# A change to a kernel

A Trainium2 kernel in raw Bass. Each change is traced through the code before it is run; then its result is given, and at the end why.

## The inputs

From the reference program:

~~~python
kernel_name = 'mk_adaln_d1_jaxref_r8_2eb056'
~~~

The reference program's inputs, by name, type and shape:

~~~text
L0_attn_x: float32 [2, 1024, 128]
L0_attn_W_dq: float32 [128, 32]
L0_attn_W_uq: float32 [32, 128]
L0_attn_W_dkv: float32 [128, 32]
L0_attn_W_uk: float32 [32, 128]
L0_attn_W_uv: float32 [32, 128]
L0_attn_W_o: float32 [128, 128]
L0_ffn_Wr1: float32 [128, 32]
L0_ffn_br1: float32 [32]
L0_ffn_Wr2: float32 [32, 8]
L0_ffn_br2: float32 [8]
L0_ffn_Ws1: float32 [128, 512]
L0_ffn_bs1: float32 [512]
L0_ffn_Ws2: float32 [512, 128]
L0_ffn_bs2: float32 [128]
L0_ffn_We1: float32 [8, 128, 512]
L0_ffn_be1: float32 [8, 512]
L0_ffn_We2: float32 [8, 512, 128]
L0_ffn_be2: float32 [8, 128]
L0_c: float32 [2, 128]
L0_wmod: float32 [128, 768]
~~~

## The kernel

This version passes the check below. Parts that the changes do not touch are left out, as marked.

~~~python
from contextlib import ExitStack
import concourse.bass as bass
from concourse import mybir
ALU = mybir.AluOpType
ACT = mybir.ActivationFunctionType
AX_X = mybir.AxisListType.X
F32 = mybir.dt.float32
BF16 = mybir.dt.bfloat16
U32 = mybir.dt.uint32
I32 = mybir.dt.int32
P = 128
LOWEST = -3.0e38
ONES2 = 1.0019378662109375
EPS = 1e-5
HQ = 4
DK = 8
VW = 32
NEG_ROW = 96
CROSS = 72
HALF = 512
QW = HQ * HALF
NBUF = 5
# ... lines 23 to 41 left out
MAXU = max_units()
SCORE = score_units()
NM = len(MAXU)
NU = len(SCORE)
GROUPS = [(c, j) for c in range(2) for j in range(4 * c + 4)]
NG = len(GROUPS)
LAST_MAX = [max(k for k, m in enumerate(MAXU) if m[0] == c) for c in range(2)]
FIRST_SCORE = [min(k for k, u in enumerate(SCORE) if u[0] == c) for c in range(2)]
LAST_SCORE = [max(k for k, u in enumerate(SCORE) if u[0:2] == g) for g in GROUPS]
FIRST_OF = [min(k for k, u in enumerate(SCORE) if u[0:2] == g) for g in GROUPS]
LAST_GROUP = [max(k for k, g in enumerate(GROUPS) if g[0] == c) for c in range(2)]
AHEAD = 26
CATCH_UP = 14
SPLIT = 5
LAG = 3
OUT = 3
def attention_order(tasks):
# ... lines 59 to 63 left out
    def turn_due():
        for x in turns:
            x[0] -= 1
        while turns and turns[0][0] <= 0:
            order.append(("turn", *turns.pop(0)[1]))
    def next_max():
        turn_due()
        if maxes:
            t, k = maxes.pop(0)
            order.append(("max", t, k))
            if k in LAST_MAX:
                turns.append([SPLIT, (t, LAST_MAX.index(k))])
    for _ in range(AHEAD):
        next_max()
    for g in range(tasks * NU):
        order.append(("score", g // NU, g % NU))
        for _ in range(2 if g < CATCH_UP else 1):
            next_max()
        while group < tasks * NG and NU * (group // NG) + LAST_SCORE[group % NG] <= g - LAG:
            order.append(("weigh", group // NG, group % NG))
# ... lines 84 to 95 left out
def adaln_layer(nc, x, cT, wmod, wdqT, wdkvT, wuq, wuk, wuv, wo, wr1, br1, wr2, br2,
                ws1, ws2, bs2, we1, we2, be2, b1T, out):
    B, S, C = x.shape
    assert (B, S, C) == (2, 1024, 128)
    NT = B * S // P
    NE = we1.shape[0]
    FF = ws1.shape[1]
    NF = FF // P
    NQ = 16 // HQ
    T = B * NQ
    ORDER = attention_order(T)
    AUX = [x for x in ORDER if x[0] in ("max", "turn", "out")]
    PLACE = {x: a for a, x in enumerate(AUX)}
    RING = 3
    NLOAD = 21
    STEPS = 4
    FIRST_STEPS = 3
    TOK = B * S
    ROUTED = (2 * TOK + NE * (P - 1)) // P + 1
    ROWS = 8
    assert ROUTED % ROWS == 0
    FREE = 4
    with ExitStack() as ctx:
        def sb(name, shape, dt):
            return ctx.enter_context(nc.sbuf_tensor(name, shape, dt))
        def sem(name):
            return ctx.enter_context(nc.semaphore(name))
        sc = ctx.enter_context(nc.psum_tensor("sc", [P, RING, 512], F32))
        mx = ctx.enter_context(nc.psum_tensor("mx", [P, RING, 512], F32))
        oacc = ctx.enter_context(nc.psum_tensor("oacc", [P, 2, 512], F32))
        aux = mx[:, 1:3, :]
        bank = [sc[:, 0, :], sc[:, 1, :], sc[:, 2, :], mx[:, 0, :]]
        x_sb = sb("x_sb", [P, NT, C], F32)
        cT_sb = sb("cT_sb", [P, B], F32)
        cs = sb("cs", [P, B], F32)
        csB = sb("csB", [P, B, P], F32)
        wmod_sb = sb("wmod_sb", [P, 6 * C], F32)
        wd_sb = sb("wd_sb", [32, 2, C], F32)
        wu_sb = sb("wu_sb", [32, 3, C], F32)
        wo_sb = sb("wo_sb", [P, C], F32)
# ... lines 136 to 142 left out
        after = sb("after", [P, HQ, P], BF16)
        later = sb("later", [P, HQ, P], BF16)
        iota8 = sb("iota8", [P, NE], F32)
        wqkv = sb("wqkv", [P, 3, C], F32)
        modT = sb("modT", [P, 6, B], F32)
        scl = sb("scl", [P, 2, B], F32)
        gB = sb("gB", [P, 2, B, C], F32)
        wog = sb("wog", [P, B, C], F32)
# ... lines 151 to 156 left out
        hT = sb("hT", [P, NT * P], F32)
        parts = sb("parts", [P, 2, 3, NT * P], BF16)
        valt = sb("valt", [P, NT, C], F32)
        S3 = sb("S3", [P, 3, 2, HQ * S], BF16)
        vb = sb("vb", [P, 2, 8, HQ, VW], F32)
        pr = sb("pr", [P, NBUF, HQ, HALF], F32)
# ... lines 163 to 165 left out
        gsgn, gabs = (pr[:, 0, k, 0:2 * B * C].rearrange("p (k b c) -> p k b c", k=2, b=B) for k in range(2))
        neg3 = sb("neg3", [P, 2, 3, HQ * 4], BF16)
        negT = sb("negT", [3 * HQ * 4, 2, P], BF16)
        osb = sb("osb", [P, 2, 512], F32)
        r1 = osb
        rden = sb("rden", [P, 2, 4, HQ], F32)
        attn = sb("attn", [P, NT, C], F32)
        xn = attn
        aT = hT[:, 0:1024].rearrange("p (a n) -> p a n", a=2)
        sT = pr[:, 0:2, :, :]
        weights = S3[:, 0:2, :, :].rearrange("p s a n -> p (s a n)").bitcast(F32).rearrange("p (e n) -> p e n", e=NE)
        free = parts[:, :, :, :].rearrange("p a b n -> p (a b n)")
# ... lines 178 to 193 left out
        r1T = sb("r1T", [33, NT * P], F32)
# ... lines 195 to 219 left out
        before = spare[:, 0, 128:128 + NE * NE].rearrange("p (a e) -> p a e", e=NE)
# ... lines 221 to 230 left out
        bcur = sb("bcur", [P, FREE, NF], F32)
        sh_up = sb("sh_up", [P, FF], F32)
        sh_dn = sb("sh_dn", [P, NF, C], F32)
        kd = nc.dram_tensor("k_parts", [T, HQ, 3, DK, S], BF16, kind="Internal").ap()
        qd = nc.dram_tensor("q_parts", [T, HQ, 3, DK, S], BF16, kind="Internal").ap()
        hd = nc.dram_tensor("hidden_rows", [TOK, C], F32, kind="Internal").ap()
        yd = nc.dram_tensor("sorted_results", [ROUTED * P, C], F32, kind="Internal").ap()
        names = """x_in0 x_in1 w_in w2_in parts_out0 parts_out1 s_in0 s_in1 s_in2 negrow y_out y_done ew_in h2_out
            rows_in0 rows_in1 rows_in2 rows_in3 y_stored0 y_stored1 yk_in0 yk_in1 yk_in2 yk_in3
            chosen_ready prefix_ready rowmod_ready h2_ready onehot_ready tiled_ready numbered inv_sum
            inv_ready idx_ready te_ready xt_ready xt_done up_w down_w
            const_ready pad_ready chain_v chain_p chain_a cs_ready csb_ready comp_ready wqkv_ready mod_ready mod_done
            var_ready std_ready xn_ready xT_ready hT_ready qk_ready hi_ready r1_ready mid_ready lo_ready
            v_ready v_done aux_ready aux_free negm_ready neg3_ready score_ready exp_done
            vb_ready pv_done o_done at_ready at_done pj_ready x2_done var2_ready std2_ready
# ... lines 246 to 249 left out
        x_in = [s["x_in0"], s["x_in1"]]
        parts_out = [s["parts_out0"], s["parts_out1"]]
        s_in = [s[f"s_in{k}"] for k in range(3)]
        rows_in = [s[f"rows_in{k}"] for k in range(FREE)]
        y_stored = [s[f"y_stored{k}"] for k in range(2)]
        yk_in = [s[f"yk_in{k}"] for k in range(4)]
        block = ctx.enter_context(nc.Block())
        QK = [(b, kq, half) for b in range(B) for kq in range(2) for half in range(2)]
        qk_bank = [bank[2], bank[3], oacc[:, 1, :]]
        def place_of(t):
            return (t + 1) % 3, t // NQ, t % NQ
        @block.sync
        def _(sp):
            xv = x.rearrange("b (n p) c -> b p n c", p=P)
            sp.dma_start(x_sb[:, 0:8, :], xv[0]).then_inc(x_in[0], 16)
            sp.dma_start(x_sb[:, 8:16, :], xv[1]).then_inc(x_in[1], 16)
            for dst, src in ((wr1_sb[:, :], wr1), (br1_sb[:, :], br1), (wr2_sb[0:32, :], wr2),
                             (wr2_sb[32:33, :], br2), (be2_sb[0:NE, :], be2), (be2_sb[NE:NE + 1, :], bs2),
                             (b1_sb[:, :], b1T), (sh_up[:, :], ws1),
                             (sh_dn[:, :, :], ws2.rearrange("(f p) c -> p f c", p=P))):
                sp.dma_start(dst, src).then_inc(s["w2_in"], 16)
            def store_parts(b):
                for kq, dst in ((0, kd), (1, qd)):
                    for part in range(3):
                        done = 4 * b + 2 * kq + 2
                        sp.wait_ge((s["hi_ready"], s["mid_ready"], s["lo_ready"])[part], done)
                        sp.dma_start(
                            dst[NQ * b:NQ * b + NQ, :, part, :, :].rearrange("t h d n -> (t h) d n"),
                            parts[:, kq, part, b * S:(b + 1) * S]).then_inc(parts_out[b], 16)
            def load(t):
                r3, b, u = place_of(t)
                sp.wait_ge(parts_out[b], 96)
                if t >= 3:
                    sp.wait_ge(s["score_ready"], NU * (t - 2))
                kt = kd[NQ * b + u:NQ * b + u + 1].rearrange("t h a d n -> (t h) a d n")
                qt = qd[NQ * b + u:NQ * b + u + 1].rearrange("t h a d n -> (t h) a d n")
                for a in range(3):
                    sp.dma_start(S3[24 * a:24 * a + 24, r3, 0, :].rearrange("r (h n) -> r h n", h=HQ),
                                 kt.rearrange("h b d n -> (b d) h n")).then_inc(s_in[r3], 16)
                    for b3 in range(3):
                        r = 24 * a + 8 * b3
                        for c in range(2):
                            sp.dma_start(S3[r:r + 8, r3, 1, QW * c:QW * c + QW].rearrange("r (h n) -> r h n", h=HQ),
                                         qt[:, a, :, HALF * c:HALF * c + HALF].rearrange("h d n -> d h n")
                                         ).then_inc(s_in[r3], 16)
            def neg_rows(t, c):
                r3, _, _ = place_of(t)
                sp.wait_ge(s["aux_free"], PLACE["turn", t, c] + 1)
                sp.dma_start(S3[NEG_ROW:NEG_ROW + 3, r3, 1, QW * c:QW * c + QW].rearrange("r (s q) -> r s q", q=P),
                             negT[:, c, :]).then_inc(s["negrow"], 16)
            store_parts(0)
            sp.wait_ge(s["pad_ready"], 1)
            load(0)
            load(1)
            store_parts(1)
            load(2)
            for t in range(T):
                for c in range(2):
                    neg_rows(t, c)
                if t >= 1 and t + 2 < T:
                    load(t + 2)
            sp.wait_ge(s["score_ready"], NU * (T - 1))
            sp.dma_start(weights[:, :, 0:FF], we1.rearrange("e c f -> c e f")).then_inc(s["ew_in"], 16)
            for f in range(NF):
                sp.dma_start(weights[:, :, FF + C * f:FF + C * f + C],
                             we2.rearrange("e (f p) c -> f p e c", p=P)[f]).then_inc(s["ew_in"], 16)
            sp.wait_ge(s["h2_ready"], 1)
            sp.dma_start(hd.rearrange("(n p) c -> p n c", p=P), rows).then_inc(s["h2_out"], 16)
            G = ROWS // 2
# ... lines 319 to 330 left out
        def _(pool):
            link = [0]
            def chained(ins):
                link[0] += 1
                ins.then_inc(s["chain_p"], 1)
                pool.wait_ge(s["chain_p"], link[0])
# ... lines 337 to 339 left out
            pool.tensor_copy(identb[:, :], ident[:, :]).then_inc(s["const_ready"], 1)
# ... lines 341 to 344 left out
            pool.affine_select(out=later[:, :, :], in_=later[:, :, :], compare_op=ALU.is_ge, fill=LOWEST,
                               base=0, pattern=[[0, HQ], [-1, P]], channel_multiplier=1).then_inc(s["const_ready"], 1)
            pool.memset(mxp[:, :, :, :, :], LOWEST).then_inc(s["const_ready"], 1)
            pool.iota(iota8[:, :], pattern=[[1, NE]], base=0, channel_multiplier=0,
                      allow_small_or_imprecise_dtypes=True).then_inc(s["const_ready"], 1)
            for k in range(2):
                pool.sem_inc(y_stored[k], 1)
            pool.wait_ge(s["const_ready"], 5)
            for r3 in (1, 2, 0):
                chained(pool.memset(S3[64:128, r3, :, :].bitcast(F32), 0.0))
                ins = pool.memset(S3[NEG_ROW:NEG_ROW + 3, r3, 0, :].bitcast(F32), ONES2)
                if r3:
                    chained(ins)
            ins.then_inc(s["pad_ready"], 1)
            pool.memset(r1T[32:33, :], 1.0).then_inc(s["pad_ready"], 1)
            pool.wait_ge(s["pad_ready"], 2)
            for n, (b, kq, half) in enumerate(QK):
                cols = slice(b * S + 512 * half, b * S + 512 * half + 512)
                pool.wait_ge(s["mid_ready"], n + 1)
                pool.tensor_tensor(parts[:, kq, 2, cols], r1[:, n % 2, :], parts[:, kq, 1, cols],
                                   ALU.subtract).then_inc(s["lo_ready"], 1)
                if n == 3:
                    chained(pool.memset(vb[:, :, :, :, :], 0.0))
                    chained(pool.memset(vb[:, :, :, :, DK:DK + 1], 1.0))
            chained(pool.memset(wgt[:, :, NE:NE + 1], 1.0))
            chained(pool.memset(ones[:, :], 1.0))
            chained(pool.memset(chosen[:, 0:NE], 0.0))
# ... lines 372 to 427 left out
        @block.scalar
        def _(act):
            act.sem_inc(s["y_done"], 2)
            for dst, src in ((cT_sb[:, :], cT), (wmod_sb[:, :], wmod), (wd_sb[:, 0, :], wdqT), (wd_sb[:, 1, :], wdkvT),
                             (wu_sb[:, 0, :], wuq), (wu_sb[:, 1, :], wuk), (wu_sb[:, 2, :], wuv), (wo_sb[:, :], wo)):
                act.dma_start(dst, src).then_inc(s["w_in"], 16)
            act.wait_ge(s["w_in"], 128)
            act.activation(cs[:, :], cT_sb[:, :], ACT.Silu).then_inc(s["cs_ready"], 1)
            def root(b):
                act.wait_ge(s["var_ready"], b + 1)
                act.activation(std[:, 8 * b:8 * b + 8], var[:, 8 * b:8 * b + 8], ACT.Sqrt).then_inc(s["std_ready"], 1)
            def h_out(g):
                act.wait_ge(s["xT_ready"], g + 1)
                if g == 0:
                    act.wait_ge(s["mod_done"], 1)
                act.activation(hT[:, 512 * g:512 * g + 512], bank[g % 2], ACT.Identity,
                               bias=modT[:, 0, g // 2:g // 2 + 1],
                               scale=scl[:, 0, g // 2:g // 2 + 1]).then_inc(s["hT_ready"], 1)
            def hi(n):
                b, kq, half = QK[n]
                act.wait_ge(s["qk_ready"], n + 1)
                act.activation(parts[:, kq, 0, b * S + 512 * half:b * S + 512 * half + 512], qk_bank[n % 3],
                               ACT.Copy).then_inc(s["hi_ready"], 1)
            def mid(n):
                b, kq, half = QK[n]
                act.wait_ge(s["r1_ready"], n + 1)
                act.activation(parts[:, kq, 1, b * S + 512 * half:b * S + 512 * half + 512], r1[:, n % 2, :],
                               ACT.Copy).then_inc(s["mid_ready"], 1)
            def v_out(g):
                act.wait_ge(s["v_ready"], g + 1)
                act.activation(
                    valt[:, 4 * g:4 * g + 4, :], aux[:, g % 2, :].rearrange("p (n c) -> p n c", n=4),
                    ACT.Copy).then_inc(s["v_done"], 1)
            for b in range(B):
                root(b)
                h_out(2 * b)
                h_out(2 * b + 1)
                for k in range(4):
                    hi(4 * b + k)
                    if k:
                        mid(4 * b + k - 1)
                mid(4 * b + 3)
                v_out(2 * b)
                v_out(2 * b + 1)
            def exps(t, k):
                c, j, h, n, q0, w, _ = SCORE[k]
                g = NU * t + k
                group = NG * t + GROUPS.index((c, j))
                if h == 0 and group >= NBUF:
                    act.wait_ge(s["pv_done"], group - NBUF + 1)
                act.wait_ge(s["score_ready"], g + 1)
                src = sc[:, g % RING, 0:n * w].rearrange("p (h n) -> p h n", h=n)
                at = q0 - HALF * c
                act.activation(pr[:, group % NBUF, h:h + n, at:at + w], src, ACT.Exp,
                               scale=float(DK) ** -0.5).then_inc(s["exp_done"], 1)
            def o_out(t, c):
                act.wait_ge(s["pv_done"], NG * t + LAST_GROUP[c] + 1)
                if t >= 1:
                    act.wait_ge(s["aux_ready"], PLACE["out", t - 1, c] + 1)
                act.activation(osb[:, c, :], oacc[:, c, :], ACT.Copy).then_inc(s["o_done"], 1)
# ... lines 488 to 539 left out
            G = ROWS // 2
# ... lines 541 to 552 left out
        def _(dve):
            link = [0]
            def chained(ins):
                link[0] += 1
                ins.then_inc(s["chain_v"], 1)
                dve.wait_ge(s["chain_v"], link[0])
            def tile_stats(n):
                dve.bn_stats(stats[:, n, :], x_sb[:, n, :])
            def rstd(ns, wait):
                dve.wait_ge(*wait)
                chained(dve.reciprocal(rst[:, ns], std[:, ns]))
                chained(dve.tensor_tensor(nwt[:, ns], rst[:, ns], rst[:, ns], ALU.mult))
                chained(dve.tensor_tensor(nwt[:, ns], nwt[:, ns], var[:, ns], ALU.mult))
                chained(dve.tensor_scalar(nwt[:, ns], nwt[:, ns], -0.5, 1.5, ALU.mult, ALU.add))
                chained(dve.tensor_tensor(rst[:, ns], rst[:, ns], nwt[:, ns], ALU.mult))
            def aggregate(ns, done):
                ins = None
                for n in ns:
                    ins = dve.bn_stats(stats[:, n, :], x_sb[:, n, :])
                chained(ins)
                for n in ns:
                    ins = dve.bn_aggr(mv[:, n, :], stats[:, n, :])
                chained(ins)
                dve.tensor_scalar(var[:, ns[0]:ns[-1] + 1], mv[:, ns[0]:ns[-1] + 1, 1], EPS, None,
                                  ALU.add).then_inc(done, 1)
            def normalise(n, done):
                dve.tensor_scalar(xn[:, n, :], x_sb[:, n, :], mv[:, n, 0:1], rst[:, n:n + 1], ALU.subtract,
                                  ALU.mult).then_inc(done, 1)
            dve.wait_ge(x_in[0], 16)
            aggregate(list(range(8)), s["var_ready"])
            dve.wait_ge(s["cs_ready"], 1)
            for b in range(B):
                ins = dve.tensor_copy(csB[:, b, :], cs[:, b:b + 1].broadcast_to([P, P]))
            ins.then_inc(s["csb_ready"], 1)
            dve.wait_ge(s["comp_ready"], 1)
            dve.tensor_copy(wqkv[:, :, :], aux[:, 0, 0:384].rearrange("p (a c) -> p a c", a=3)).then_inc(s["wqkv_ready"], 1)
            rstd(slice(0, 8), (s["std_ready"], 1))
            for n in range(8):
                normalise(n, s["xn_ready"])
            dve.wait_ge(s["mod_ready"], 1)
            chained(dve.tensor_copy(modT[:, :, :], aux[:, 1, 0:12].rearrange("p (j b) -> p j b", b=B)))
            for k in range(2):
                ins = dve.tensor_scalar(scl[:, k, :], modT[:, 3 * k + 1, :], 1.0, None, ALU.add)
            ins.then_inc(s["mod_done"], 1)
            gps = oacc[:, 0, :].rearrange("p (k b c) -> p k b c", k=2, b=B)
            chained(dve.tensor_scalar(gsgn[:, :, :, :], gps, 0.0, 2.0, ALU.is_ge, ALU.mult))
            chained(dve.tensor_scalar(gsgn[:, :, :, :], gsgn[:, :, :, :], -1.0, None, ALU.add))
            chained(dve.tensor_tensor(gabs[:, :, :, :], gps, gsgn[:, :, :, :], ALU.mult))
            chained(dve.scalar_tensor_tensor(out=gB[:, :, :, :], in0=gabs[:, :, :, :], scalar=0.25,
                                             in1=gsgn[:, :, :, :], op0=ALU.max, op1=ALU.mult))
            for b in range(B):
                ins = dve.tensor_tensor(wog[:, b, :], wo_sb[:, :], gB[:, 0, b, :], ALU.mult)
            ins.then_inc(s["wog_ready"], 1)
            def residue(n):
                b, kq, half = QK[n]
                dve.wait_ge(s["hi_ready"], n + 1)
                if n >= 2:
                    dve.wait_ge(s["lo_ready"], n - 1)
                dve.tensor_tensor(r1[:, n % 2, :], qk_bank[n % 3],
                                  parts[:, kq, 0, b * S + 512 * half:b * S + 512 * half + 512],
                                  ALU.subtract).then_inc(s["r1_ready"], 1)
            for n in range(4):
                residue(n)
            dve.wait_ge(x_in[1], 16)
            aggregate(list(range(8, 16)), s["var_ready"])
            rstd(slice(8, 16), (s["std_ready"], 2))
            for n in range(8, 16):
                normalise(n, s["xn_ready"])
            for n in range(4, 8):
                residue(n)
            def max_unit(t, k, a):
                c, i, h, n, _, w, _, place = MAXU[k]
                dve.wait_ge(s["aux_ready"], a + 1)
                dve.tensor_reduce(mxp[:, c, place, h:h + n, i - 4 * c], mx[:, a % RING, 0:n * w].rearrange(
                    "p (h n) -> p h n", h=n), AX_X, ALU.max).then_inc(s["aux_free"], 1)
            def maxima(t, c, a):
                dve.wait_ge(s["aux_free"], a + 1)
# ... lines 630 to 637 left out
                dve.tensor_copy(negT[:, c, :], mx[0:3 * HQ * 4, a % RING, 0:64].bitcast(BF16)).then_inc(s["aux_free"], 1)
# ... lines 639 to 710 left out
            def wt_out(g):
                dve.wait_ge(s["wt_ready"], g + 1)
                dve.tensor_copy(wT[:, 512 * g:512 * g + 512], aux[0:NE + 1, g % 2, :]).then_inc(s["wT_ready"], 1)
# ... lines 714 to 746 left out
            def down_bank(c):
                return oacc[:, c % 2, :].rearrange("p (n c) -> p n c", n=4)
# ... lines 749 to 763 left out
            def x_copy(i, j):
                dve.wait_ge(s["xt_ready"], FREE + i + 1)
                dve.tensor_copy(xTg[:, j % 2, :], aux[:, j % 2, 0:P]).then_inc(s["xt_done"], 1)
# ... lines 767 to 806 left out
            for g in range(4):
# ... lines 808 to 817 left out
                chained(dve.tensor_tensor(yk[:, 0, tiles, :], yk[:, 0, tiles, :], gate, ALU.mult))
                dve.tensor_tensor(yout[:, tiles, :], yk[:, 0, tiles, :], acc[:, tiles, :], ALU.add).then_inc(s["y_ready"], 1)
        @block.tensor
        def _(pe):
            pe.sem_inc(s["xt_ready"], FREE)
            pe.wait_ge(s["w_in"], 128)
            for k in range(3):
                ins = pe.matmul(aux[:, 0, P * k:P * k + P], wd_sb[:, min(k, 1), :], wu_sb[:, k, :],
                                start=True, stop=True)
            ins.then_inc(s["comp_ready"], 1)
            pe.wait_ge(s["cs_ready"], 1)
            for j in range(6):
                pe.matmul(aux[:, 1, 2 * j:2 * j + 2], wmod_sb[:, C * j:C * j + C], cs[:, :], start=True, stop=True)
            pe.wait_ge(s["csb_ready"], 1)
            for k in range(2):
                for b in range(B):
                    ins = pe.matmul(oacc[:, 0, P * (2 * k + b):P * (2 * k + b) + P], csB[:, b, :],
                                    wmod_sb[:, C * (3 * k + 2):C * (3 * k + 3)], start=True, stop=True)
            ins.then_inc(s["mod_ready"], 1)
            pe.wait_ge(s["const_ready"], 2)
            def x_turn(g):
                if g >= 2:
                    pe.wait_ge(s["hT_ready"], g - 1)
                for i in range(4):
                    n = 4 * g + i
                    pe.wait_ge(s["xn_ready"], n + 1)
                    ins = pe.transpose(bank[g % 2][:, P * i:P * i + P], xn[:, n, :], ident[:, :])
                ins.then_inc(s["xT_ready"], 1)
            def project(n):
                b, kq, half = QK[n]
                pe.wait_ge(s["hT_ready"], 2 * b + half + 1)
                if n >= 3:
                    pe.wait_ge(s["r1_ready"], n - 2)
                pe.matmul(qk_bank[n % 3], wqkv[:, 1 - kq, :], hT[:, b * S + 512 * half:b * S + 512 * half + 512],
                          start=True, stop=True).then_inc(s["qk_ready"], 1)
            def project_v(g):
                if g >= 2:
                    pe.wait_ge(s["v_done"], g - 1)
                elif g == 1:
                    pe.wait_ge(s["mod_done"], 1)
                for i in range(4):
                    n = 4 * g + i
                    ins = pe.matmul(aux[:, g % 2, P * i:P * i + P], hT[:, P * n:P * n + P], wqkv[:, 2, :],
                                    start=True, stop=True)
                ins.then_inc(s["v_ready"], 1)
            x_turn(0)
            x_turn(1)
            pe.wait_ge(s["wqkv_ready"], 1)
            for n in range(4):
                project(n)
            project_v(0)
            project_v(1)
            x_turn(2)
            x_turn(3)
            for n in range(4, 8):
                project(n)
            project_v(2)
            project_v(3)
            def max_scores(t, k, a):
                c, i, h0, n, k0, w, diagonal, _ = MAXU[k]
                r3, _, _ = place_of(t)
                if a >= RING:
                    pe.wait_ge(s["aux_free"], a - RING + 1)
                if k == 0:
                    pe.wait_ge(s_in[r3], 16 * NLOAD * (t // 3 + 1))
                dst = mx[:, a % RING, :]
                for m in range(n):
                    q = QW * (i // 4) + HALF * (h0 + m) + P * (i % 4)
                    kk = S * (h0 + m) + k0
                    ins = pe.matmul(dst[:, w * m:w * m + w], S3[0:CROSS, r3, 1, q:q + P],
                                    S3[0:CROSS, r3, 0, kk:kk + w], start=(m == 0), stop=True,
                                    skip_group_check=(m > 0))
                if diagonal:
                    ins = pe.matmul(dst[:, 0:n * w].rearrange("p (h n) -> p h n", h=n)[:, :, w - P:w], identb[:, :],
                                    later[:, 0:n, :], start=False, stop=True, skip_group_check=True)
                ins.then_inc(s["aux_ready"], 1)
# ... lines 894 to 898 left out
            def score_unit(t, k):
                c, j, h0, n, q0, w, diagonal = SCORE[k]
                r3, _, _ = place_of(t)
                g = NU * t + k
                if g >= RING:
                    pe.wait_ge(s["exp_done"], g - RING + 1)
                if k == FIRST_SCORE[c]:
                    pe.wait_ge(s["negrow"], 16 * (2 * t + c + 1))
                dst = sc[:, g % RING, :]
                for m in range(n):
                    kk = S * (h0 + m) + P * j
                    q = QW * c + HALF * (h0 + m) + q0 - HALF * c
                    ins = pe.matmul(dst[:, w * m:w * m + w], S3[0:NEG_ROW + 3, r3, 0, kk:kk + P],
                                    S3[0:NEG_ROW + 3, r3, 1, q:q + w], start=(m == 0), stop=True,
                                    skip_group_check=(m > 0))
                if diagonal:
                    ins = pe.matmul(dst[:, 0:n * w].rearrange("p (h n) -> p h n", h=n)[:, :, 0:P], identb[:, :],
                                    after[:, 0:n, :], start=False, stop=True, skip_group_check=True)
                ins.then_inc(s["score_ready"], 1)
            def weigh(t, k):
                c, j = GROUPS[k]
# ... lines 920 to 930 left out
            def turn_out(t, c, a):
                pe.wait_ge(s["o_done"], 2 * t + c + 1)
                pe.wait_ge(s["aux_free"], a - RING + 1)
                for i in range(4):
                    ins = pe.transpose(mx[:, a % RING, P * i:P * i + P], osb[:, c, P * i:P * i + P], ident[:, :])
                ins.then_inc(s["aux_ready"], 1)
            pe.wait_ge(s["v_done"], 4)
            pe.wait_ge(s["r1_ready"], 8)
            for kind, t, k in ORDER:
                if kind == "max":
                    max_scores(t, k, PLACE[kind, t, k])
# ... lines 942 to 1094 left out
def kernel(**inputs):
# ... lines 1096 to 1101 left out
    NE, F = a["ffn_be1"].shape
# ... lines 1103 to 1112 left out
    for name, v in data.items():
        v = _np.ascontiguousarray(v)
        arrays[f"in_{name}"] = v
        args.append(nc.dram_tensor(f"in_{name}", v.shape, _mybir.dt.from_np(v.dtype), kind="ExternalInput").ap())
    out = nc.dram_tensor("out_y", a["attn_x"].shape, _mybir.dt.float32, kind="ExternalOutput").ap()
# ... lines 1118 to 1121 left out
~~~

## The check

Each version is built for the chip and then run in the instruction-level simulator with its race detector on. The run must end, and the outputs must be finite and agree with the reference within bounds. A version can fail by a data race, a semaphore race, a deadlock, NaN or inf, wrong values, a read of memory that it has not written, or a refusal by the build. The simulator fills memory that was never written with NaN and refuses most reads of bytes that still belong to an earlier tile. The race detector takes semaphore waits and drains, with what follows from them, as order. Queue order serves between TensorE's matmuls and transposes, except in the row-tile case below; on another engine it does not order a compute instruction's write after an earlier compute instruction's read, whatever the distance. It also counts as data races, when nothing orders them, two engines on one PSUM bank and 32-partition quadrant, reads included; two matmuls from different row tiles of one tiling mode into one bank and quadrant; and two Pool instructions in which different Q7 cores both read or both write the same 16 partitions, the cores being counted from each operand's start partition. A wait on an engine's compute instruction covers its earlier compute instructions. Most reads of SBUF or PSUM bytes last written under another tensor's name are refused, padding included.

## Change 1, to the kernel above

~~~diff
--- before.py
+++ after.py
@@ -15,7 +15,6 @@
 HQ = 4
 DK = 8
 VW = 32
-NEG_ROW = 96
 CROSS = 72
 HALF = 512
 QW = HQ * HALF
@@ -50,8 +49,8 @@
 LAST_SCORE = [max(k for k, u in enumerate(SCORE) if u[0:2] == g) for g in GROUPS]
 FIRST_OF = [min(k for k, u in enumerate(SCORE) if u[0:2] == g) for g in GROUPS]
 LAST_GROUP = [max(k for k, g in enumerate(GROUPS) if g[0] == c) for c in range(2)]
-AHEAD = 26
-CATCH_UP = 14
+AHEAD = 18
+CATCH_UP = 11
 SPLIT = 5
 LAG = 3
 OUT = 3
@@ -77,7 +76,7 @@
         next_max()
     for g in range(tasks * NU):
         order.append(("score", g // NU, g % NU))
-        for _ in range(2 if g < CATCH_UP else 1):
+        for _ in range(3 if g < CATCH_UP else 1):
             next_max()
         while group < tasks * NG and NU * (group // NG) + LAST_SCORE[group % NG] <= g - LAG:
             order.append(("weigh", group // NG, group % NG))
@@ -171,6 +170,7 @@
         rden = sb("rden", [P, 2, 4, HQ], F32)
         attn = sb("attn", [P, NT, C], F32)
         xn = attn
+        ones3 = pr[0:3, NBUF - 1, :, :].rearrange("p h n -> p (h n)").bitcast(BF16)
         aT = hT[:, 0:1024].rearrange("p (a n) -> p a n", a=2)
         sT = pr[:, 0:2, :, :]
         weights = S3[:, 0:2, :, :].rearrange("p s a n -> p (s a n)").bitcast(F32).rearrange("p (e n) -> p e n", e=NE)
@@ -231,15 +231,15 @@
         bcur = sb("bcur", [P, FREE, NF], F32)
         sh_up = sb("sh_up", [P, FF], F32)
         sh_dn = sb("sh_dn", [P, NF, C], F32)
-        kd = nc.dram_tensor("k_parts", [T, HQ, 3, DK, S], BF16, kind="Internal").ap()
-        qd = nc.dram_tensor("q_parts", [T, HQ, 3, DK, S], BF16, kind="Internal").ap()
+        kd = nc.dram_tensor("k_parts", [T, HQ, DK, 3, S], BF16, kind="Internal").ap()
+        qd = nc.dram_tensor("q_parts", [T, HQ, DK, 3, S], BF16, kind="Internal").ap()
         hd = nc.dram_tensor("hidden_rows", [TOK, C], F32, kind="Internal").ap()
         yd = nc.dram_tensor("sorted_results", [ROUTED * P, C], F32, kind="Internal").ap()
-        names = """x_in0 x_in1 w_in w2_in parts_out0 parts_out1 s_in0 s_in1 s_in2 negrow y_out y_done ew_in h2_out
+        names = """x_in0 x_in1 c_in wm_in wq_in w2_in first_out parts_out0 parts_out1 ones_out first_in s_in0 s_in1 s_in2 negrow y_out y_done ew_in h2_out
             rows_in0 rows_in1 rows_in2 rows_in3 y_stored0 y_stored1 yk_in0 yk_in1 yk_in2 yk_in3
             chosen_ready prefix_ready rowmod_ready h2_ready onehot_ready tiled_ready numbered inv_sum
             inv_ready idx_ready te_ready xt_ready xt_done up_w down_w
-            const_ready pad_ready chain_v chain_p chain_a cs_ready csb_ready comp_ready wqkv_ready mod_ready mod_done
+            const_ready pad_ready chain_v chain_p chain_a cs_ready csb_ready comp_ready wqkv_ready mod_ready mod_done gates_ready gates_read
             var_ready std_ready xn_ready xT_ready hT_ready qk_ready hi_ready r1_ready mid_ready lo_ready
             v_ready v_done aux_ready aux_free negm_ready neg3_ready score_ready exp_done
             vb_ready pv_done o_done at_ready at_done pj_ready x2_done var2_ready std2_ready
@@ -254,8 +254,10 @@
         y_stored = [s[f"y_stored{k}"] for k in range(2)]
         yk_in = [s[f"yk_in{k}"] for k in range(4)]
         block = ctx.enter_context(nc.Block())
-        QK = [(b, kq, half) for b in range(B) for kq in range(2) for half in range(2)]
-        qk_bank = [bank[2], bank[3], oacc[:, 1, :]]
+        QK = [(b, kq, half) for b in range(B) for half in range(2) for kq in range(2)]
+        done = lambda b, kq, half: QK.index((b, kq, half)) + 1
+        qk_bank = [bank[2], oacc[:, 0, :], oacc[:, 1, :]]
+        v_bank = [aux[:, 0, :], aux[:, 1, :], bank[0], bank[1]]
         def place_of(t):
             return (t + 1) % 3, t // NQ, t % NQ
         @block.sync
@@ -263,50 +265,68 @@
             xv = x.rearrange("b (n p) c -> b p n c", p=P)
             sp.dma_start(x_sb[:, 0:8, :], xv[0]).then_inc(x_in[0], 16)
             sp.dma_start(x_sb[:, 8:16, :], xv[1]).then_inc(x_in[1], 16)
+            def store_first(half):
+                cols = slice(HALF * half, HALF * half + HALF)
+                for kq, dst in ((0, kd), (1, qd)):
+                    for part in range(3):
+                        sp.wait_ge((s["hi_ready"], s["mid_ready"], s["lo_ready"])[part], done(0, kq, half))
+                        sp.dma_start(dst[0, :, :, part, cols].rearrange("h d n -> (h d) n"),
+                                     parts[0:HQ * DK, kq, part, cols]).then_inc(s["first_out"], 16)
+            def store_parts(b):
+                own = 0 if b else HQ * DK
+                for kq, dst in ((0, kd), (1, qd)):
+                    for part in range(3):
+                        sp.wait_ge((s["hi_ready"], s["mid_ready"], s["lo_ready"])[part], done(b, kq, 1))
+                        sp.dma_start(dst.rearrange("t h d a n -> (t h d) a n")[P * b + own:P * b + P, part, :],
+                                     parts[own:P, kq, part, b * S:(b + 1) * S]).then_inc(parts_out[b], 16)
+            def load_k(t, cols, sem):
+                r3, _, _ = place_of(t)
+                src = kd[t].rearrange("h d a n -> (d a) h n")
+                for a in range(3):
+                    sp.dma_start(S3[24 * a:24 * a + 24, r3, 0, :].rearrange("r (h n) -> r h n", h=HQ)[:, :, cols],
+                                 src[:, :, cols]).then_inc(sem, 16)
+            def load_q(t, c, sem):
+                r3, _, _ = place_of(t)
+                src = qd[t].rearrange("h d a n -> d a h n")
+                for a in range(3):
+                    for b3 in range(3):
+                        sp.dma_start(S3[24 * a + b3:24 * a + 24:3, r3, 1, QW * c:QW * c + QW].rearrange(
+                            "r (h n) -> r h n", h=HQ), src[:, a, :, HALF * c:HALF * c + HALF]).then_inc(sem, 16)
+            def load(t):
+                r3, b, _ = place_of(t)
+                sp.wait_ge(parts_out[b], 96)
+                if t >= 3:
+                    sp.wait_ge(s["score_ready"], NU * (t - 2))
+                load_k(t, slice(0, S), s_in[r3])
+                for c in range(2):
+                    load_q(t, c, s_in[r3])
+            def neg_rows(t, c):
+                r3, _, _ = place_of(t)
+                sp.wait_ge(s["aux_free"], PLACE["turn", t, c] + 1)
+                sp.dma_start(S3[CROSS:CROSS + 3, r3, 1, QW * c:QW * c + QW].rearrange("r (s q) -> r s q", q=P),
+                             negT[:, c, :]).then_inc(s["negrow"], 16)
+            sp.wait_ge(x_in[1], 16)
             for dst, src in ((wr1_sb[:, :], wr1), (br1_sb[:, :], br1), (wr2_sb[0:32, :], wr2),
                              (wr2_sb[32:33, :], br2), (be2_sb[0:NE, :], be2), (be2_sb[NE:NE + 1, :], bs2),
                              (b1_sb[:, :], b1T), (sh_up[:, :], ws1),
                              (sh_dn[:, :, :], ws2.rearrange("(f p) c -> p f c", p=P))):
                 sp.dma_start(dst, src).then_inc(s["w2_in"], 16)
-            def store_parts(b):
-                for kq, dst in ((0, kd), (1, qd)):
-                    for part in range(3):
-                        done = 4 * b + 2 * kq + 2
-                        sp.wait_ge((s["hi_ready"], s["mid_ready"], s["lo_ready"])[part], done)
-                        sp.dma_start(
-                            dst[NQ * b:NQ * b + NQ, :, part, :, :].rearrange("t h d n -> (t h) d n"),
-                            parts[:, kq, part, b * S:(b + 1) * S]).then_inc(parts_out[b], 16)
-            def load(t):
-                r3, b, u = place_of(t)
-                sp.wait_ge(parts_out[b], 96)
-                if t >= 3:
-                    sp.wait_ge(s["score_ready"], NU * (t - 2))
-                kt = kd[NQ * b + u:NQ * b + u + 1].rearrange("t h a d n -> (t h) a d n")
-                qt = qd[NQ * b + u:NQ * b + u + 1].rearrange("t h a d n -> (t h) a d n")
-                for a in range(3):
-                    sp.dma_start(S3[24 * a:24 * a + 24, r3, 0, :].rearrange("r (h n) -> r h n", h=HQ),
-                                 kt.rearrange("h b d n -> (b d) h n")).then_inc(s_in[r3], 16)
-                    for b3 in range(3):
-                        r = 24 * a + 8 * b3
-                        for c in range(2):
-                            sp.dma_start(S3[r:r + 8, r3, 1, QW * c:QW * c + QW].rearrange("r (h n) -> r h n", h=HQ),
-                                         qt[:, a, :, HALF * c:HALF * c + HALF].rearrange("h d n -> d h n")
-                                         ).then_inc(s_in[r3], 16)
-            def neg_rows(t, c):
-                r3, _, _ = place_of(t)
-                sp.wait_ge(s["aux_free"], PLACE["turn", t, c] + 1)
-                sp.dma_start(S3[NEG_ROW:NEG_ROW + 3, r3, 1, QW * c:QW * c + QW].rearrange("r (s q) -> r s q", q=P),
-                             negT[:, c, :]).then_inc(s["negrow"], 16)
+            for c in range(2):
+                store_first(c)
+                sp.wait_ge(s["first_out"], 96 * c + 48)
+                load_k(0, slice(HALF * c, HALF * c + HALF), s["first_in"])
+                sp.wait_ge(s["first_out"], 96 * c + 96)
+                load_q(0, c, s["first_in"])
             store_parts(0)
-            sp.wait_ge(s["pad_ready"], 1)
-            load(0)
             load(1)
+            neg_rows(0, 0)
             store_parts(1)
+            neg_rows(0, 1)
             load(2)
-            for t in range(T):
+            for t in range(1, T):
                 for c in range(2):
                     neg_rows(t, c)
-                if t >= 1 and t + 2 < T:
+                if t + 2 < T:
                     load(t + 2)
             sp.wait_ge(s["score_ready"], NU * (T - 1))
             sp.dma_start(weights[:, :, 0:FF], we1.rearrange("e c f -> c e f")).then_inc(s["ew_in"], 16)
@@ -347,25 +367,20 @@
             pool.memset(mxp[:, :, :, :, :], LOWEST).then_inc(s["const_ready"], 1)
             pool.iota(iota8[:, :], pattern=[[1, NE]], base=0, channel_multiplier=0,
                       allow_small_or_imprecise_dtypes=True).then_inc(s["const_ready"], 1)
+            chained(pool.memset(ones3[:, :].bitcast(F32), ONES2))
+            pool.sem_inc(s["pad_ready"], 1)
+            chained(pool.memset(vb[:, :, :, :, :], 0.0))
+            chained(pool.memset(vb[:, :, :, :, DK:DK + 1], 1.0))
             for k in range(2):
                 pool.sem_inc(y_stored[k], 1)
             pool.wait_ge(s["const_ready"], 5)
-            for r3 in (1, 2, 0):
-                chained(pool.memset(S3[64:128, r3, :, :].bitcast(F32), 0.0))
-                ins = pool.memset(S3[NEG_ROW:NEG_ROW + 3, r3, 0, :].bitcast(F32), ONES2)
-                if r3:
-                    chained(ins)
-            ins.then_inc(s["pad_ready"], 1)
-            pool.memset(r1T[32:33, :], 1.0).then_inc(s["pad_ready"], 1)
-            pool.wait_ge(s["pad_ready"], 2)
             for n, (b, kq, half) in enumerate(QK):
                 cols = slice(b * S + 512 * half, b * S + 512 * half + 512)
                 pool.wait_ge(s["mid_ready"], n + 1)
                 pool.tensor_tensor(parts[:, kq, 2, cols], r1[:, n % 2, :], parts[:, kq, 1, cols],
                                    ALU.subtract).then_inc(s["lo_ready"], 1)
-                if n == 3:
-                    chained(pool.memset(vb[:, :, :, :, :], 0.0))
-                    chained(pool.memset(vb[:, :, :, :, DK:DK + 1], 1.0))
+            pool.memset(r1T[32:33, :], 1.0).then_inc(s["pad_ready"], 1)
+            pool.wait_ge(s["pad_ready"], 2)
             chained(pool.memset(wgt[:, :, NE:NE + 1], 1.0))
             chained(pool.memset(ones[:, :], 1.0))
             chained(pool.memset(chosen[:, 0:NE], 0.0))
@@ -428,11 +443,16 @@
         @block.scalar
         def _(act):
             act.sem_inc(s["y_done"], 2)
-            for dst, src in ((cT_sb[:, :], cT), (wmod_sb[:, :], wmod), (wd_sb[:, 0, :], wdqT), (wd_sb[:, 1, :], wdkvT),
-                             (wu_sb[:, 0, :], wuq), (wu_sb[:, 1, :], wuk), (wu_sb[:, 2, :], wuv), (wo_sb[:, :], wo)):
-                act.dma_start(dst, src).then_inc(s["w_in"], 16)
-            act.wait_ge(s["w_in"], 128)
+            act.dma_start(cT_sb[:, :], cT).then_inc(s["c_in"], 16)
+            act.dma_start(wmod_sb[:, :], wmod).then_inc(s["wm_in"], 16)
+            for dst, src in ((wd_sb[:, 0, :], wdqT), (wd_sb[:, 1, :], wdkvT), (wu_sb[:, 0, :], wuq),
+                             (wu_sb[:, 1, :], wuk), (wu_sb[:, 2, :], wuv), (wo_sb[:, :], wo)):
+                act.dma_start(dst, src).then_inc(s["wq_in"], 16)
+            act.wait_ge(s["c_in"], 16)
             act.activation(cs[:, :], cT_sb[:, :], ACT.Silu).then_inc(s["cs_ready"], 1)
+            act.wait_ge(s["pad_ready"], 1)
+            for r3 in range(3):
+                act.dma_start(S3[CROSS:CROSS + 3, r3, 0, :], ones3[:, :]).then_inc(s["ones_out"], 16)
             def root(b):
                 act.wait_ge(s["var_ready"], b + 1)
                 act.activation(std[:, 8 * b:8 * b + 8], var[:, 8 * b:8 * b + 8], ACT.Sqrt).then_inc(s["std_ready"], 1)
@@ -456,19 +476,28 @@
             def v_out(g):
                 act.wait_ge(s["v_ready"], g + 1)
                 act.activation(
-                    valt[:, 4 * g:4 * g + 4, :], aux[:, g % 2, :].rearrange("p (n c) -> p n c", n=4),
+                    valt[:, 4 * g:4 * g + 4, :], v_bank[g].rearrange("p (n c) -> p n c", n=4),
                     ACT.Copy).then_inc(s["v_done"], 1)
-            for b in range(B):
-                root(b)
-                h_out(2 * b)
-                h_out(2 * b + 1)
-                for k in range(4):
-                    hi(4 * b + k)
-                    if k:
-                        mid(4 * b + k - 1)
-                mid(4 * b + 3)
-                v_out(2 * b)
-                v_out(2 * b + 1)
+            root(0)
+            h_out(0)
+            h_out(1)
+            for n in (0, 2):
+                hi(n)
+                hi(n + 1)
+                mid(n)
+                mid(n + 1)
+            root(1)
+            h_out(2)
+            h_out(3)
+            v_out(0)
+            v_out(1)
+            for n in (4, 6):
+                hi(n)
+                hi(n + 1)
+                mid(n)
+                mid(n + 1)
+            v_out(2)
+            v_out(3)
             def exps(t, k):
                 c, j, h, n, q0, w, _ = SCORE[k]
                 g = NU * t + k
@@ -578,31 +607,6 @@
             def normalise(n, done):
                 dve.tensor_scalar(xn[:, n, :], x_sb[:, n, :], mv[:, n, 0:1], rst[:, n:n + 1], ALU.subtract,
                                   ALU.mult).then_inc(done, 1)
-            dve.wait_ge(x_in[0], 16)
-            aggregate(list(range(8)), s["var_ready"])
-            dve.wait_ge(s["cs_ready"], 1)
-            for b in range(B):
-                ins = dve.tensor_copy(csB[:, b, :], cs[:, b:b + 1].broadcast_to([P, P]))
-            ins.then_inc(s["csb_ready"], 1)
-            dve.wait_ge(s["comp_ready"], 1)
-            dve.tensor_copy(wqkv[:, :, :], aux[:, 0, 0:384].rearrange("p (a c) -> p a c", a=3)).then_inc(s["wqkv_ready"], 1)
-            rstd(slice(0, 8), (s["std_ready"], 1))
-            for n in range(8):
-                normalise(n, s["xn_ready"])
-            dve.wait_ge(s["mod_ready"], 1)
-            chained(dve.tensor_copy(modT[:, :, :], aux[:, 1, 0:12].rearrange("p (j b) -> p j b", b=B)))
-            for k in range(2):
-                ins = dve.tensor_scalar(scl[:, k, :], modT[:, 3 * k + 1, :], 1.0, None, ALU.add)
-            ins.then_inc(s["mod_done"], 1)
-            gps = oacc[:, 0, :].rearrange("p (k b c) -> p k b c", k=2, b=B)
-            chained(dve.tensor_scalar(gsgn[:, :, :, :], gps, 0.0, 2.0, ALU.is_ge, ALU.mult))
-            chained(dve.tensor_scalar(gsgn[:, :, :, :], gsgn[:, :, :, :], -1.0, None, ALU.add))
-            chained(dve.tensor_tensor(gabs[:, :, :, :], gps, gsgn[:, :, :, :], ALU.mult))
-            chained(dve.scalar_tensor_tensor(out=gB[:, :, :, :], in0=gabs[:, :, :, :], scalar=0.25,
-                                             in1=gsgn[:, :, :, :], op0=ALU.max, op1=ALU.mult))
-            for b in range(B):
-                ins = dve.tensor_tensor(wog[:, b, :], wo_sb[:, :], gB[:, 0, b, :], ALU.mult)
-            ins.then_inc(s["wog_ready"], 1)
             def residue(n):
                 b, kq, half = QK[n]
                 dve.wait_ge(s["hi_ready"], n + 1)
@@ -611,15 +615,49 @@
                 dve.tensor_tensor(r1[:, n % 2, :], qk_bank[n % 3],
                                   parts[:, kq, 0, b * S + 512 * half:b * S + 512 * half + 512],
                                   ALU.subtract).then_inc(s["r1_ready"], 1)
+            dve.wait_ge(x_in[0], 16)
+            aggregate(list(range(8)), s["var_ready"])
+            rstd(slice(0, 8), (s["std_ready"], 1))
             for n in range(4):
-                residue(n)
+                normalise(n, s["xn_ready"])
+            dve.wait_ge(s["mod_ready"], 1)
+            chained(dve.tensor_copy(modT[:, :, :], aux[:, 1, 0:12].rearrange("p (j b) -> p j b", b=B)))
+            for k in range(2):
+                ins = dve.tensor_scalar(scl[:, k, :], modT[:, 3 * k + 1, :], 1.0, None, ALU.add)
+            ins.then_inc(s["mod_done"], 1)
+            dve.wait_ge(s["comp_ready"], 1)
+            dve.tensor_copy(wqkv[:, :, :], aux[:, 0, 0:384].rearrange("p (a c) -> p a c", a=3)).then_inc(s["wqkv_ready"], 1)
+            for n in range(4, 8):
+                normalise(n, s["xn_ready"])
             dve.wait_ge(x_in[1], 16)
             aggregate(list(range(8, 16)), s["var_ready"])
+            residue(0)
+            residue(1)
+            dve.wait_ge(s["cs_ready"], 1)
+            for b in range(B):
+                ins = dve.tensor_copy(csB[:, b, :], cs[:, b:b + 1].broadcast_to([P, P]))
+            ins.then_inc(s["csb_ready"], 1)
+            residue(2)
+            residue(3)
             rstd(slice(8, 16), (s["std_ready"], 2))
             for n in range(8, 16):
                 normalise(n, s["xn_ready"])
-            for n in range(4, 8):
-                residue(n)
+            residue(4)
+            residue(5)
+            dve.wait_ge(s["gates_ready"], 1)
+            gps = bank[3].rearrange("p (k b c) -> p k b c", k=2, b=B)
+            chained(dve.tensor_scalar(gsgn[:, :, :, :], gps, 0.0, 2.0, ALU.is_ge, ALU.mult))
+            chained(dve.tensor_scalar(gsgn[:, :, :, :], gsgn[:, :, :, :], -1.0, None, ALU.add))
+            chained(dve.tensor_tensor(gabs[:, :, :, :], gps, gsgn[:, :, :, :], ALU.mult))
+            dve.sem_inc(s["gates_read"], 1)
+            chained(dve.scalar_tensor_tensor(out=gB[:, :, :, :], in0=gabs[:, :, :, :], scalar=0.25,
+                                             in1=gsgn[:, :, :, :], op0=ALU.max, op1=ALU.mult))
+            residue(6)
+            residue(7)
+            dve.wait_ge(s["wq_in"], 96)
+            for b in range(B):
+                ins = dve.tensor_tensor(wog[:, b, :], wo_sb[:, :], gB[:, 0, b, :], ALU.mult)
+            ins.then_inc(s["wog_ready"], 1)
             def max_unit(t, k, a):
                 c, i, h, n, _, w, _, place = MAXU[k]
                 dve.wait_ge(s["aux_ready"], a + 1)
@@ -820,21 +858,24 @@
         @block.tensor
         def _(pe):
             pe.sem_inc(s["xt_ready"], FREE)
-            pe.wait_ge(s["w_in"], 128)
+            pe.wait_ge(s["cs_ready"], 1)
+            pe.wait_ge(s["wm_in"], 16)
+            for j in range(6):
+                ins = pe.matmul(aux[:, 1, 2 * j:2 * j + 2], wmod_sb[:, C * j:C * j + C], cs[:, :], start=True, stop=True)
+            ins.then_inc(s["mod_ready"], 1)
+            pe.wait_ge(s["wq_in"], 96)
             for k in range(3):
                 ins = pe.matmul(aux[:, 0, P * k:P * k + P], wd_sb[:, min(k, 1), :], wu_sb[:, k, :],
                                 start=True, stop=True)
             ins.then_inc(s["comp_ready"], 1)
-            pe.wait_ge(s["cs_ready"], 1)
-            for j in range(6):
-                pe.matmul(aux[:, 1, 2 * j:2 * j + 2], wmod_sb[:, C * j:C * j + C], cs[:, :], start=True, stop=True)
-            pe.wait_ge(s["csb_ready"], 1)
-            for k in range(2):
-                for b in range(B):
-                    ins = pe.matmul(oacc[:, 0, P * (2 * k + b):P * (2 * k + b) + P], csB[:, b, :],
-                                    wmod_sb[:, C * (3 * k + 2):C * (3 * k + 3)], start=True, stop=True)
-            ins.then_inc(s["mod_ready"], 1)
             pe.wait_ge(s["const_ready"], 2)
+            def gates():
+                pe.wait_ge(s["csb_ready"], 1)
+                for k in range(2):
+                    for b in range(B):
+                        ins = pe.matmul(bank[3][:, P * (2 * k + b):P * (2 * k + b) + P], csB[:, b, :],
+                                        wmod_sb[:, C * (3 * k + 2):C * (3 * k + 3)], start=True, stop=True)
+                ins.then_inc(s["gates_ready"], 1)
             def x_turn(g):
                 if g >= 2:
                     pe.wait_ge(s["hT_ready"], g - 1)
@@ -852,12 +893,12 @@
                           start=True, stop=True).then_inc(s["qk_ready"], 1)
             def project_v(g):
                 if g >= 2:
-                    pe.wait_ge(s["v_done"], g - 1)
+                    pe.wait_ge(s["hT_ready"], g + 1)
                 elif g == 1:
                     pe.wait_ge(s["mod_done"], 1)
                 for i in range(4):
                     n = 4 * g + i
-                    ins = pe.matmul(aux[:, g % 2, P * i:P * i + P], hT[:, P * n:P * n + P], wqkv[:, 2, :],
+                    ins = pe.matmul(v_bank[g][:, P * i:P * i + P], hT[:, P * n:P * n + P], wqkv[:, 2, :],
                                     start=True, stop=True)
                 ins.then_inc(s["v_ready"], 1)
             x_turn(0)
@@ -865,12 +906,15 @@
             pe.wait_ge(s["wqkv_ready"], 1)
             for n in range(4):
                 project(n)
+            x_turn(2)
+            x_turn(3)
             project_v(0)
             project_v(1)
-            x_turn(2)
-            x_turn(3)
-            for n in range(4, 8):
-                project(n)
+            project(4)
+            project(5)
+            gates()
+            project(6)
+            project(7)
             project_v(2)
             project_v(3)
             def max_scores(t, k, a):
@@ -879,7 +923,10 @@
                 if a >= RING:
                     pe.wait_ge(s["aux_free"], a - RING + 1)
                 if k == 0:
-                    pe.wait_ge(s_in[r3], 16 * NLOAD * (t // 3 + 1))
+                    if t:
+                        pe.wait_ge(s_in[r3], 16 * NLOAD * (t // 3 + (t % 3 > 0)))
+                if t == 0 and k in (0, LAST_MAX[0] + 1):
+                    pe.wait_ge(s["first_in"], 16 * 12 * (2 if k else 1))
                 dst = mx[:, a % RING, :]
                 for m in range(n):
                     q = QW * (i // 4) + HALF * (h0 + m) + P * (i % 4)
@@ -902,14 +949,18 @@
                 g = NU * t + k
                 if g >= RING:
                     pe.wait_ge(s["exp_done"], g - RING + 1)
+                if g == 0:
+                    pe.wait_ge(s["ones_out"], 48)
+                    pe.wait_ge(s["v_done"], 4)
+                    pe.wait_ge(s["r1_ready"], 8)
                 if k == FIRST_SCORE[c]:
                     pe.wait_ge(s["negrow"], 16 * (2 * t + c + 1))
                 dst = sc[:, g % RING, :]
                 for m in range(n):
                     kk = S * (h0 + m) + P * j
                     q = QW * c + HALF * (h0 + m) + q0 - HALF * c
-                    ins = pe.matmul(dst[:, w * m:w * m + w], S3[0:NEG_ROW + 3, r3, 0, kk:kk + P],
-                                    S3[0:NEG_ROW + 3, r3, 1, q:q + w], start=(m == 0), stop=True,
+                    ins = pe.matmul(dst[:, w * m:w * m + w], S3[0:CROSS + 3, r3, 0, kk:kk + P],
+                                    S3[0:CROSS + 3, r3, 1, q:q + w], start=(m == 0), stop=True,
                                     skip_group_check=(m > 0))
                 if diagonal:
                     ins = pe.matmul(dst[:, 0:n * w].rearrange("p (h n) -> p h n", h=n)[:, :, 0:P], identb[:, :],
@@ -934,8 +985,8 @@
                 for i in range(4):
                     ins = pe.transpose(mx[:, a % RING, P * i:P * i + P], osb[:, c, P * i:P * i + P], ident[:, :])
                 ins.then_inc(s["aux_ready"], 1)
-            pe.wait_ge(s["v_done"], 4)
-            pe.wait_ge(s["r1_ready"], 8)
+            pe.wait_ge(s["v_done"], 2)
+            pe.wait_ge(s["gates_read"], 1)
             for kind, t, k in ORDER:
                 if kind == "max":
                     max_scores(t, k, PLACE[kind, t, k])
~~~

### Trace

1. The hunks, in order.
   - Constants: `NEG_ROW` is removed, `AHEAD` goes 26 to 18, `CATCH_UP` 14 to 11, with three maxima per early score.
   - `ones3` is a view of `pr[0:3, 4]`.
   - `kd` and `qd` become `[T, HQ, DK, 3, S]`.
   - New semaphores: `c_in`, `wm_in`, `wq_in`, `first_out`, `ones_out`, `first_in`, `gates_ready`, `gates_read`. `w_in` stops being used.
   - `QK` runs half before kq; `qk_bank` becomes sc2, oacc0, oacc1; `v_bank` becomes mx1, mx2, sc0, sc1.
   - SP: `store_first`, `load_k`, `load_q`, and task 0 fetched in two halves.
   - Pool: the memsets of S3 go, the `vb` memsets move earlier, the `r1T` memset later.
   - ACT: weight loads split, ones copied by DMA, work reordered.
   - DVE: work reordered, gates read from mx0.
   - PE: modulation first, `gates()` later, waits moved to score 0.

2. Schedule constants. Does each turn precede the score that needs it? `max_units` and `score_units` are left out. If each unit fills at most 512 columns, c=0 has 1+2+4+4 = 11 maxima and c=1 has 27; the scores come to 11 and 27 as well. Turn (0,0) falls at call 16, within 18. Turn (0,1) falls at call 43, and 18+3·9 = 45 calls are done after score 8, before score 11. The steady lead is 18+2·11 = 40, equal to the old 26+14. No cycle shows.

3. `ones3`. `pr[0:3, 4]` flattens to 2048 F32, hence 4096 BF16, the width of `S3[72:75, r3, 0, :]`. `ONES2` has the bits 0x3F803F80, two bf16 ones. Pool writes it, `chained` waits, and `sem_inc(pad_ready)` releases ACT's `wait_ge(s["pad_ready"], 1)`. Could `exps` overwrite buffer 4 while the copy reads it? Score 0 waits for `ones_out` 48, the full total of three DMAs, and every `exps` follows a score.

4. S3 rows. Scores now read rows 0 to 74: 72 loaded, three from ones or `negT`. Rows 72 to 95 need no zeros, since nothing printed reads rows 75 and up before `weights` is loaded. K row 24a+3d+part and Q row `24a+b3` in steps of 3 pair k part b3 with q part a at the same d, as a split product needs. `load` makes 3+18 = 21 DMAs, equal to `NLOAD`. Task 0 no longer uses `s_in[1]`, and for t=3 the count 3//3+0 = 1 fits.

5. Front-end banks. `project(3)` waits `r1_ready` 1 before reusing sc2, and the matching `hi(0)` came before `residue(0)`. `project_v(2)` writes sc0 after `hT_ready` 3, so `h_out(2)` has read it; `project_v(3)` does the same with sc1 and 4. `project_v(1)` overwrites mx2 after `mod_done`. `gates()` writes mx0, which has no earlier user. The max loop waits `v_done` 2 and `gates_read` 1, and `gates_read` is issued after a chained read of `gps`. Score 0 waits `v_done` 4 and `r1_ready` 8, which clears sc0, sc1, sc2 and oacc before use.

6. Does the reordered front end close a cycle? DVE computes the second variance before `residue(0)`, so ACT's `root(1)` can run after `mid(3)`. `residue(2)` needs `lo_ready` 1, from `mid(0)`, from `r1_ready` 1. The csB copies precede `gates()` on DVE, and `residue(5)` needs only `project(5)`, which PE issues before `gates()`. `residue(6)` follows `gates_ready`, and `project(6)` follows `gates()` with `r1_ready` 4. All of these advance. `gsgn` lives in `pr[:, 0]`; its last read is chained before `residue(6)`, so `r1_ready` 8 covers it.

7. `r1T` row 32 is now written after all `lo_ready` increments. Its reader and the signal to it lie in left-out lines, so nothing is concluded there.

8. The half stores: `store_first(c)` runs whole before any wait on its result:
   `parts[0:HQ * DK, kq, part, cols]).then_inc(s["first_out"], 16)`.
   For c=0 SP issues three DMAs into `kd[0]` and then three into `qd[0]`, all on one semaphore; the waits between are only on `hi_ready`, `mid_ready` and `lo_ready`. Afterwards comes `sp.wait_ge(s["first_out"], 96 * c + 48)`, that is 48, and then `load_k(0, ...)` reads `kd[0]`.
   Does 48 mean that the K stores landed? Six DMAs can contribute up to 96. The Q stores may supply part of the 48. The wait on `lo_ready` before the last Q store shows that a compute instruction finished, not that a DMA landed.

9. Could one queue's order rescue step 8? The Trainium skill's DMA page says completion is not FIFO per issuing engine, that a DMA's increment arrives in pieces from up to 16 engines, and that two DMAs in flight sharing one semaphore can meet the earlier one's threshold early. Here both groups are on SP and in flight together with no wait on `first_out` between them. So the threshold of 48 can be met by different increments, and `load_k` may read `kd` before its bytes land. For c=1 the threshold is 144 with the total going to 192, and the same holds. The thresholds 96 and 192 are full totals at their points and are sound.

10. `first_in` has the same shape. Each half adds 3+9 = 12 DMAs, 192. PE waits 192 at k=0. SP, after `load_q(0, 0)`, goes on to `store_first(1)` and the second half's loads, which add to `first_in` without waiting for PE or for the first 192. So the first-half wait on PE can also be met by second-half increments. The 384 wait at unit 11 is a full total.

11. Does the older code contain such partial waits, so that they would be harmless? `s_in[r3]` is refilled only after `score_ready` shows that PE passed its wait. `negrow` 16 is followed by the second DMA only after `aux_free` of turn (0,1), which PE issues after score 0 (step 2). `parts_out` is waited at 96, its whole total. Those waits each had a single set of increments; `first_out` and `first_in` do not.

12. The weighing. Layout, banks, ones rows and schedule hold on the printed lines. The fault met first is SP's wait for `first_out` at 48 with six unordered DMAs issued against it, and it is present on every schedule as an ambiguity of increments; `first_in` at 192 follows. The stale read of `kd` is a consequence of the same wait, so a report as a data race is the nearest alternative. The forecast is a semaphore race.

Verdict before the run: it fails with a semaphore race (chance of passing: 10 in 100).

### Result

The version failed with a semaphore race.

~~~text
SemaphoreRace: SP (I-77) waits for semaphore $106 first_out >= 48, which can be met by SP (I-65) (incremented it to 16), SP (I-67) (incremented it to 32), SP (I-69) (incremented it to 48) and also by SP (I-71) (incremented it to 64), SP (I-73) (incremented it to 80), SP (I-75) (incremented it to 96): on hardware the wait may pass after either.
~~~

## Trying a fix

Step 8 found it: I-77 is the wait for 48, I-65 to I-69 the K stores, I-71 to I-75 the Q stores. Step 10's `first_in` needs the same separation. The moved `r1T` memset also lacks a wait after Pool's last full-partition subtraction, whose cores differ.

~~~diff
--- before.py
+++ after.py
@@ -236,5 +236,5 @@
         hd = nc.dram_tensor("hidden_rows", [TOK, C], F32, kind="Internal").ap()
         yd = nc.dram_tensor("sorted_results", [ROUTED * P, C], F32, kind="Internal").ap()
-        names = """x_in0 x_in1 c_in wm_in wq_in w2_in first_out parts_out0 parts_out1 ones_out first_in s_in0 s_in1 s_in2 negrow y_out y_done ew_in h2_out
+        names = """x_in0 x_in1 c_in wm_in wq_in w2_in first_out0 first_out1 parts_out0 parts_out1 ones_out first_in0 first_in1 s_in0 s_in1 s_in2 negrow y_out y_done ew_in h2_out
             rows_in0 rows_in1 rows_in2 rows_in3 y_stored0 y_stored1 yk_in0 yk_in1 yk_in2 yk_in3
             chosen_ready prefix_ready rowmod_ready h2_ready onehot_ready tiled_ready numbered inv_sum
@@ -272,5 +272,5 @@
                         sp.wait_ge((s["hi_ready"], s["mid_ready"], s["lo_ready"])[part], done(0, kq, half))
                         sp.dma_start(dst[0, :, :, part, cols].rearrange("h d n -> (h d) n"),
-                                     parts[0:HQ * DK, kq, part, cols]).then_inc(s["first_out"], 16)
+                                     parts[0:HQ * DK, kq, part, cols]).then_inc(s[f"first_out{kq}"], 16)
             def store_parts(b):
                 own = 0 if b else HQ * DK
@@ -314,8 +314,8 @@
             for c in range(2):
                 store_first(c)
-                sp.wait_ge(s["first_out"], 96 * c + 48)
-                load_k(0, slice(HALF * c, HALF * c + HALF), s["first_in"])
-                sp.wait_ge(s["first_out"], 96 * c + 96)
-                load_q(0, c, s["first_in"])
+                sp.wait_ge(s["first_out0"], 48 * c + 48)
+                load_k(0, slice(HALF * c, HALF * c + HALF), s[f"first_in{c}"])
+                sp.wait_ge(s["first_out1"], 48 * c + 48)
+                load_q(0, c, s[f"first_in{c}"])
             store_parts(0)
             load(1)
@@ -380,4 +380,5 @@
                 pool.tensor_tensor(parts[:, kq, 2, cols], r1[:, n % 2, :], parts[:, kq, 1, cols],
                                    ALU.subtract).then_inc(s["lo_ready"], 1)
+            pool.wait_ge(s["lo_ready"], len(QK))
             pool.memset(r1T[32:33, :], 1.0).then_inc(s["pad_ready"], 1)
             pool.wait_ge(s["pad_ready"], 2)
@@ -927,5 +928,5 @@
                         pe.wait_ge(s_in[r3], 16 * NLOAD * (t // 3 + (t % 3 > 0)))
                 if t == 0 and k in (0, LAST_MAX[0] + 1):
-                    pe.wait_ge(s["first_in"], 16 * 12 * (2 if k else 1))
+                    pe.wait_ge(s["first_in1" if k else "first_in0"], 16 * 12)
                 dst = mx[:, a % RING, :]
                 for m in range(n):
~~~

K and Q stores now count separately, and SP issues the second half's stores only after both first-half waits, so 48 and then 96 are full totals. Each `first_in` semaphore gets one set of 192. Pool's wait for `lo_ready` 8 is met by the loop above it. Two more semaphores are taken. The main risk is a fault in left-out lines that relied on the old order of `r1T`, `osb` or the rows of S3. Chance of passing: 77 in 100.

The patched version passed the check.

The patched version passed, though it was not run on a chip. It cures the fault: K and Q stores count apart, and each half's loads have their own semaphore. The 144 wait, `first_in` and Pool's new wait had no run alone, so the need for each is argued from code only. The patch gives up any overlap of the `r1T` memset with Pool's last subtractions and takes two more semaphores; nothing of the change is undone.

## Why change 1 failed

A threshold on a shared semaphore proves a group landed only if no other increment can stand in for one that it counts: a foreign one that could do so must be ordered after the wait, or after the counted ones. The check applies this rule. Before the change, `load` waited for `parts_out[b]` at 96, the whole total of six stores.

A chip could be harmed: `load_k` may read bytes of `kd[0]` that have not landed, and the Trainium skill's DMA page reports stale reads from such sharing on trn2.

The trace in hindsight. The forecast was right. Step 8 decided it by asking whether 48 means that the K stores landed, and step 9 ruled out queue order as a rescue. Step 2's unit counts rest on left-out lines.

The result settles the doubt about 48; the 144 wait and step 10's `first_in` fault are not in the message. Step 10 holds in the code, and the patched version removes that fault with `first_in0` and `first_in1`, each waited at `16 * 12`. Step 6 says that `residue(5)` needs only `project(5)`; it also waits for `lo_ready` 4, which comes without `gates()`, so the step's conclusion stands. Step 7 is false where it says that `r1T` row 32 is written after all `lo_ready` increments: the memset only follows the last subtraction in Pool's queue, and no wait in change 1 keeps its core, counted from partition 32, behind the different core that writes partitions 32 to 47 in that subtraction. The patched version adds a wait there, but no run showed a failure at that place.

To carry over. When several groups of increments share one semaphore, check at each wait for at least a count that every increment that the wait does not count, and that could stand in for one that it counts, is ordered after the wait, or after the increments that it counts.
